# A change to a kernel

A Trainium2 kernel in raw Bass. Each change is traced through the code before it is run; then its result is given, and at the end why.

## The inputs

From the reference program:

~~~python
kernel_name = 'mk_seq_preln_d2_jaxref_r8_4d438c'
~~~

The reference program's inputs, by name, type and shape:

~~~text
L0_attn_query: float32 [8, 256, 256]
L0_attn_key: float32 [2, 256, 256]
L0_attn_value: float32 [2, 256, 256]
L0_attn_Wqkv: float32 [768, 256]
L0_attn_Wproj: float32 [256, 256]
L0_attn_bproj: float32 [256]
L0_ffn_select_weight: float32 [8, 256, 8]
L0_ffn_select_mean_diff: float32 [8, 256]
L0_ffn_imp_center: float32 [8]
L0_ffn_imp_slope: float32 [8]
L0_ffn_lora_update: float32 [8, 256, 8]
L0_ffn_lora_degen: float32 [8, 256, 8]
L0_ffn_bias_w: float32 [8, 256]
L0_ffn_debias_w: float32 [8, 256]
L1_attn_Wq: float32 [16, 256, 16]
L1_attn_bq: float32 [16, 16]
L1_attn_Wk: float32 [4, 256, 16]
L1_attn_bk: float32 [4, 16]
L1_attn_Wv: float32 [4, 256, 16]
L1_attn_bv: float32 [4, 16]
L1_ffn_router_w: float32 [32, 256]
L1_ffn_expert_bias: float32 [32]
L1_ffn_gate_w: float32 [32, 128, 256]
L1_ffn_up_w: float32 [32, 128, 256]
L1_ffn_down_w: float32 [32, 256, 128]
L1_ffn_shared_gate_w: float32 [128, 256]
L1_ffn_shared_up_w: float32 [128, 256]
L1_ffn_shared_down_w: float32 [256, 128]
~~~

## The kernel

This version passes the check below. Parts that the changes do not touch are left out, as marked.

~~~python
from contextlib import ExitStack
import numpy as np
import concourse.bass as bass
from concourse import mybir
ALU = mybir.AluOpType
ACT = mybir.ActivationFunctionType
AX = mybir.AxisListType
F32 = mybir.dt.float32
BF16 = mybir.dt.bfloat16
I32 = mybir.dt.int32
U32 = mybir.dt.uint32
P = 128
SEQS, SEQ, D = 8, 256, 256
TOKENS = SEQS * SEQ
TILES = TOKENS // P
KD = D // P
HEADS, HD = 16, 16
GROUPS = 4
HALVES = 2
HT = TILES // HALVES
HS = SEQS // HALVES
HTOK = TOKENS // HALVES
CHUNK = 512
CHUNKS = HTOK // CHUNK
CT = CHUNK // P
QT = SEQ // P
VW = HD + 1
PARTS = 3
STACK = 6 * HD
ROWS = STACK + 2
Q_PARTS = (0, 0, 1, 1, 0, 2)
K_PARTS = (0, 1, 0, 1, 2, 0)
EPS = 1e-5
NSEL, SELW, LORA = 8, 8, 8
FW = NSEL * SELW + NSEL + NSEL * LORA
MW = NSEL * LORA + NSEL
EXPERTS, INNER, TOPK = 32, 128, 4
MASKED = -1.0e30
BLOCKS = -(-(TOKENS * TOPK + EXPERTS * (P - 1)) // P)
BLOCKS += BLOCKS % 2
EW = 2 * KD * INNER + D
CLAMP = 7.0
P_RING = 4
LAG = 3
JOB_BANKS = 5
# ... lines 46 to 49 left out
FFN_JOBS = 2 * CHUNKS + HT // 2 + CHUNKS + HT // 2
JOB_F = 2 * CHUNKS + HT // 2
JOB_1 = JOB_F + FFN_JOBS
TURN = 6
RING_USES = []
# ... lines 55 to 60 left out
def ring_use(layer, b, s):
    return RING_USES.index((b, s))
UNITS = (
# ... lines 64 to 66 left out
DVE_STEPS = (15, 32)
def heads_of_kv(layer, h):
    return h if layer == 0 else h // (HEADS // GROUPS)
def two_block_kernel(nc, x_in, wqkv0, wproj, bproj, wffn, debias, wdown, center, slope,
                     wqkv1, bq1, bk1, bv1, router, ebias, wexp_in, out):
    ctx = ExitStack()
    with ctx:
        def sb(name, shape, dt=F32):
            return ctx.enter_context(nc.sbuf_tensor(name, shape, dt))
        def sem(name):
            return ctx.enter_context(nc.semaphore(name))
        def cut(whole, start, size, shape=None, **axes):
            part = whole[:, start:start + size]
            return part.rearrange(shape, **axes) if shape else part
# ... lines 81 to 85 left out
        attn_w = sb("attn_w", [P, KD * (3 * D + D + D + 2 * GROUPS * HD)])
        w0 = cut(attn_w, 0, KD * 3 * D, "p (k n) -> p k n", k=KD)
        wp = cut(attn_w, KD * 3 * D, KD * D, "p (k n) -> p k n", k=KD)
        w1 = cut(attn_w, KD * 4 * D, KD * (D + 2 * GROUPS * HD), "p (k n) -> p k n", k=KD)
        xb = cut(attn_w, 0, 2 * D, "p (b d) -> p b d", b=2)
        xbT = cut(attn_w, 2 * D, 2 * D, "p (b k t) -> p b k t", b=2, k=KD)
        gu = cut(attn_w, 4 * D, 4 * INNER, "p (b g i) -> p b g i", b=2, g=2)
        ge = cut(attn_w, 6 * D, 2 * INNER, "p (b i) -> p b i", b=2)
        hid = cut(attn_w, 6 * D + 2 * INNER, 2 * INNER, "p (b i) -> p b i", b=2)
# ... lines 95 to 107 left out
        ident = sb("ident", [P, P])
# ... lines 109 to 160 left out
        sg, su, se, sh = (cut(rowbuf, i * CHUNK, CHUNK) for i in range(4))
        slots_e = cut(rowbuf, 4 * CHUNK, te, tile_expert, t=TILES)
        turned_m = sb("turned_m", [P, HTOK])
        mT = turned_m[0:MW, :]
        sco = cut(turned_m, 0, te, tile_expert, t=TILES)
        sbi = cut(turned_m, te, te, tile_expert, t=TILES)
        wr = sb("wr", [P, KD, EXPERTS])
        wsh = sb("wsh", [P, EW])
        ebb = sb("ebb", [P, EXPERTS])
        iota32 = sb("iota32", [P, EXPERTS])
        iota_b = sb("iota_b", [1, BLOCKS])
        zero = sb("zero", [P, 64])
        before = sb("before", [P, P], BF16)
# ... lines 174 to 179 left out
        cnt = [cut(wd_all, i * EXPERTS, EXPERTS) for i in range(4)]
        eb_f = wd_all[0:1, 4 * EXPERTS:4 * EXPERTS + BLOCKS]
        cnti = [cut(bpb, i * EXPERTS, EXPERTS).bitcast(I32) for i in range(2)]
        slot = cut(bpb, 2 * EXPERTS, TILES * TOPK).bitcast(U32).rearrange("p (t k) -> p t k", t=TILES)
        eb_i = sb("eb_i", [1, BLOCKS], I32)
        YG = 8
        yg = cut(arena, 0, YG * D, "p (r d) -> p r d", r=YG)
        bank = [ctx.enter_context(nc.psum_tensor(f"bank{i}", [P, 512], F32)) for i in range(8)]
        unit_bank, st_bank, pv_bank, misc = bank[0:2], bank[2:5], bank[5:7], bank[7]
        scratch = [nc.dram_tensor(f"parts_dram{n}", [CHUNKS, PARTS, c, CHUNK], BF16, kind="Internal").ap()
                   for n, c in ((0, 2 * D), (1, D + GROUPS * HD))]
        xs = nc.dram_tensor("rows_by_expert", [BLOCKS * P, D], F32, kind="Internal").ap()
        ys = nc.dram_tensor("results_by_expert", [BLOCKS * P, D], F32, kind="Internal").ap()
# ... lines 193 to 200 left out
        act_step = sem("act_step")
# ... lines 202 to 225 left out
        selected = sem("selected")
        out_done = sem("out_done")
        xs_cleared = sem("xs_cleared")
        ones_placed = sem("ones_placed")
        qkv_loaded = sem("qkv_loaded")
        pvs_ready = [sem(f"pvs_ready{n}") for n in range(2)]
        divided = [sem(f"divided{n}") for n in range(2)]
# ... lines 233 to 245 left out
        blocks_ready = sem("blocks_ready")
        scattered = sem("scattered")
        moe_step = sem("moe_step")
        sgu_ready = sem("sgu_ready")
        sgu_clipped = sem("sgu_clipped")
        sexp_ready = sem("sexp_ready")
        shid_ready = sem("shid_ready")
        sdown_ready = sem("sdown_ready")
        sdown_added = sem("sdown_added")
        xb_loaded = [sem(f"xb_loaded{i}") for i in range(2)]
        xb_turned = sem("xb_turned")
        xbT_copied = sem("xbT_copied")
        gu_ready = sem("gu_ready")
        gu_clipped = sem("gu_clipped")
        ge_ready = sem("ge_ready")
        hid_step = sem("hid_step")
        hid_ready = sem("hid_ready")
        hid_turned = sem("hid_turned")
        hidT_copied = sem("hidT_copied")
        y_ready = sem("y_ready")
        yb_copied = sem("yb_copied")
        y_stored = [sem(f"y_stored{i}") for i in range(2)]
        gathered = [sem(f"gathered{i}") for i in range(8)]
        y_added = sem("y_added")
        RING = (4, 3)
        SPLITS = (SPLIT0, SPLIT1)
        LAYER_JOBS = (JOBS0, JOBS1)
        JOB0 = (0, JOB_1)
        JOBS = (len(JOBS0), JOB_1 + len(JOBS1))
        NORMS = (1, 2)
        QK_ROWS = (2 * D, D + GROUPS * HD)
        def pair_of(b, p):
            return b // 2 if isinstance(b, int) else (b - p) // 2
        def wide(row, n):
            return row.broadcast_to([P, n])
        def halves(w):
            return w.rearrange("(k p) n -> p k n", p=P)
        CONSTANTS = 13
        WEIGHTS = [
# ... lines 285 to 292 left out
        def _(sp):
            xr = x_in.rearrange("(t p) d -> p t d", p=P)
            sp.dma_start(x[:, 0:HT, :], xr[:, 0:HT, :]).then_inc(x_loaded, 16)
            sp.dma_start(w0[:, :, :], halves(wqkv0)).then_inc(qkv_loaded, 16)
            for dst, src in WEIGHTS:
                sp.dma_start(dst, src).then_inc(weights_loaded, 16)
            sp.wait_ge(x_loaded, 16)
            sp.dma_start(x[:, HT:TILES, :], xr[:, HT:TILES, :]).then_inc(x_loaded, 16)
            sp.wait_ge(constants_made, CONSTANTS)
            for n, kv in ((0, HEADS), (1, GROUPS)):
                rows = kv * HTOK // P
                for r in range(STACK, ROWS):
                    sp.dma_start(ks[n][r:r + 1, :, :], onesb[0:rows, :]).then_inc(ones_placed, 16)
            def restack(half, n):
                kv = HEADS if n == 0 else GROUPS
                per_chunk = len(SPLITS[n]) // CHUNKS
                for c in range(CHUNKS):
                    for i in range(per_chunk):
                        j = c * per_chunk + i
                        slot = j % RING[n]
                        rows = min(P, QK_ROWS[n] - i * P)
                        sp.wait_ge(low_ready[n], half * len(SPLITS[n]) + j + 1)
                        sp.dma_start(scratch[n][c, :, i * P:i * P + rows, :].rearrange("a r t -> r a t"),
                                     parts[0:rows, slot, :, :]).then_inc(saved[n][slot], 16)
                    for slot in range(RING[n]):
                        uses = len([j for j in range(len(SPLITS[n])) if j % RING[n] == slot])
                        upto = len([j for j in range((c + 1) * per_chunk) if j % RING[n] == slot])
                        sp.wait_ge(saved[n][slot], (half * uses + upto) * 16)
                    at = slice(c * CHUNK, (c + 1) * CHUNK)
                    for blk in range(6):
                        rows = slice(blk * HD, (blk + 1) * HD)
                        sp.dma_start(qs[rows, :, at],
                                     scratch[n][c, Q_PARTS[blk], 0:D, :].rearrange("(h d) t -> d h t", d=HD)
                                     ).then_inc(stacked[n][c], 16)
                        sp.dma_start(ks[n][rows, :, at],
                                     scratch[n][c, K_PARTS[blk], D:D + kv * HD, :]
                                     .rearrange("(h d) t -> d h t", d=HD)).then_inc(stacked[n][c], 16)
            def stack_maxima(half, n):
                for b in range(HS):
                    sp.wait_ge(negT_copied[n], half * HS + b + 1)
                    for part in range(2):
                        sp.dma_start(qs[STACK + part:STACK + part + 1, :, b * SEQ:(b + 1) * SEQ],
                                     negT[part * HEADS:(part + 1) * HEADS, :]).then_inc(neg_stacked[n], 16)
            for half in range(HALVES):
                restack(half, 0)
                stack_maxima(half, 0)
            sp.dma_start(xs.rearrange("(p r) (a c) -> p (r a) c", p=P, c=64),
                         zero[:, :].unsqueeze(1).broadcast_to([P, BLOCKS * D // 64, 64])).then_inc(xs_cleared, 16)
            for half in range(HALVES):
                restack(half, 1)
                stack_maxima(half, 1)
            sp.wait_ge(divided[1], SEQS * QT)
            sp.dma_start(arena[:, 0:EXPERTS * EW].rearrange("p (e w) -> p e w", e=EXPERTS),
                         wexp_in[:, 0:EXPERTS, :]).then_inc(experts_loaded, 16)
            sp.wait_ge(scattered, TILES * TOPK * 16)
            def load_block(b, p, again):
                if again:
                    sp.wait_ge(xb_turned, b - 1)
                sp.dma_start(xb[:, p, :], xs[bass.ds(b * P, P), :]).then_inc(xb_loaded[p], 16)
            load_block(0, 0, False)
            load_block(1, 1, False)
            with sp.Fori(1, BLOCKS // 2) as i:
                load_block(2 * i, 0, True)
                load_block(2 * i + 1, 1, True)
            outr = out.rearrange("(t p) d -> p t d", p=P)
            for t in range(0, TILES, 2):
                sp.wait_ge(y_added, (t + 2) * TOPK)
                sp.dma_start(outr[:, t:t + 2, :], x[:, t:t + 2, :]).then_inc(out_done, 16)
            sp.wait_ge(out_done, TILES // 2 * 16)
        @block.gpsimd
        def _(pool):
            pool.memset(ident[:, :], 0.0).then_inc(pool_step, 1)
            pool.memset(mask_s[:, :], 0.0).then_inc(pool_step, 1)
            pool.memset(mask_t[:, :], 0.0).then_inc(pool_step, 1)
            pool.memset(before[:, :], 1.0).then_inc(pool_step, 1)
            pool.memset(onesb[:, :], 1.0).then_inc(constants_made, 1)
            pool.memset(zero[:, :], 0.0).then_inc(constants_made, 1)
            pool.iota(iota32[:, :], [[1, EXPERTS]], base=0, channel_multiplier=0,
                      allow_small_or_imprecise_dtypes=True).then_inc(constants_made, 1)
            pool.memset(ones[:, :], 1.0).then_inc(constants_made, 1)
            for n in range(2):
                pool.memset(v[n][:, :, :, HD:VW], 1.0).then_inc(constants_made, 1)
            pool.iota(iota8[:, :], [[1, NSEL]], base=0, channel_multiplier=0,
                      allow_small_or_imprecise_dtypes=True).then_inc(constants_made, 1)
            pool.wait_ge(pool_step, 4)
            pool.affine_select(out=ident[:, :], in_=ident[:, :], compare_op=ALU.not_equal, fill=1.0, base=0,
                               pattern=[[-1, P]], channel_multiplier=1).then_inc(pool_step, 1)
            pool.affine_select(out=mask_s[:, :], in_=mask_s[:, :], compare_op=ALU.is_ge, fill=MASKED, base=0,
                               pattern=[[-1, P]], channel_multiplier=1).then_inc(constants_made, 1)
            pool.affine_select(out=mask_t[:, :], in_=mask_t[:, :], compare_op=ALU.is_ge, fill=MASKED, base=0,
                               pattern=[[1, P]], channel_multiplier=-1).then_inc(constants_made, 1)
            pool.affine_select(out=before[:, :], in_=before[:, :], compare_op=ALU.is_gt, fill=0.0, base=0,
                               pattern=[[1, P]], channel_multiplier=-1).then_inc(constants_made, 1)
            pool.wait_ge(pool_step, 5)
            pool.tensor_copy(identb[:, :], ident[:, :]).then_inc(constants_made, 1)
            def low_parts(half, n):
                for j, (c, kind) in enumerate(SPLITS[n]):
                    rows = GROUPS * HD if n == 1 and kind == "K0" else P
                    slot = j % RING[n]
                    pool.wait_ge(mid_ready[n], half * len(SPLITS[n]) + j + 1)
                    if rows < P:
                        pool.wait_ge(low_ready[n], half * len(SPLITS[n]) + j)
                    pool.tensor_tensor(parts[0:rows, slot, 2, :], rest[0:rows, slot, :],
                                       parts[0:rows, slot, 1, :], ALU.subtract).then_inc(low_ready[n], 1)
            for half in range(HALVES):
                low_parts(half, 0)
                pool.wait_ge(weights_loaded, 16 * len(WEIGHTS))
                pool.wait_ge(xn_ready[0], (half + 1) * HT)
                pool.tensor_tensor(x[:, bass.ds(half * HT, HT), :], x[:, bass.ds(half * HT, HT), :],
                                   bpb[:, :].unsqueeze(1).broadcast_to([P, HT, D]), ALU.add).then_inc(bias_added, 1)
            for half in range(HALVES):
                low_parts(half, 1)
            pool.iota(iota_b[:, :], [[1, BLOCKS]], base=0, channel_multiplier=0,
                      allow_small_or_imprecise_dtypes=True).then_inc(pool_step, 1)
            pool.wait_ge(xs_cleared, 16)
            pool.wait_ge(slots_ready, 1)
            for t in range(TILES):
                for k in range(TOPK):
                    pool.indirect_dma_start(xs, bass.IndirectOffsetOnAxis(ap=slot[:, t, k:k + 1], axis=0),
                                            xn4[:, t, :], None).then_inc(scattered, 16)
            for p in range(2):
                pool.wait_ge(y_stored[p], BLOCKS // 2 * 16)
            for n in range(TILES * TOPK):
                t, k = divmod(n, TOPK)
                if n >= YG:
                    pool.wait_ge(y_added, n - YG + 1)
                pool.indirect_dma_start(yg[:, n % YG, :], None, ys,
                                        bass.IndirectOffsetOnAxis(ap=slot[:, t, k:k + 1], axis=0)
                                        ).then_inc(gathered[n % YG], 16)
        @block.scalar
        def _(act):
            def deviation(half, n, k):
                act.wait_ge(var_ready[n], half * NORMS[n] + k + 1)
                act.activation(sd[:, 0:HT], var[:, 0:HT], ACT.Sqrt).then_inc(sd_ready[n], 1)
            def split(half, n):
                count = len(SPLITS[n])
                def middle(j):
                    rows = GROUPS * HD if n == 1 and SPLITS[n][j][1] == "K0" else P
                    job = JOB0[n] + LAYER_JOBS[n].index(SPLITS[n][j])
                    act.wait_ge(job_done[n], half * JOBS[n] + job + 1)
                    act.activation(parts[0:rows, j % RING[n], 1, :], rest[0:rows, j % RING[n], :],
                                   ACT.Copy).then_inc(mid_ready[n], 1)
# ... lines 435 to 455 left out
            def copy_maxima(half, n, b):
                act.wait_ge(negT_ready[n], half * HS + b + 1)
                act.activation(negT[:, :], misc[0:2 * HEADS, 0:SEQ // 2].bitcast(BF16), ACT.Copy
                               ).then_inc(negT_copied[n], 1)
            def copy_sums(half, n, b, k):
                act.wait_ge(pv_ready[n], (half * HS + b) * HEADS + 8 * (k + 1))
                if b > 0 or half > 0:
                    act.wait_ge(turned_back[n], (half * HS + b) * QT)
                act.activation(pvs[:, 2 * k:2 * k + 2, :].rearrange("p g q -> p (g q)"), pv_bank[k][:, :], ACT.Copy
                               ).then_inc(pvs_ready[n], 1)
# ... lines 466 to 488 left out
            for half in range(HALVES):
# ... lines 490 to 495 left out
                act.wait_ge(logit_ready, half + 1)
                act.activation(sc[1][:, :, :], sc[0][:, :, :], ACT.Exp, scale=-1.0).then_inc(gate_exp_ready, 1)
                deviation(half, 1, 1)
                split(half, 1)
# ... lines 500 to 502 left out
            act.wait_ge(route_ready, 1)
            act.activation(sbi, sp1, ACT.Exp).then_inc(route_act, 1)
            act.wait_ge(route_ready, 2)
            act.activation(sp1, sbi, ACT.Ln).then_inc(route_act, 1)
            act.wait_ge(route_ready, 3)
            act.activation(sco, sbi, ACT.Sqrt).then_inc(route_act, 1)
            for c in range(TOKENS // CHUNK):
                act.wait_ge(sgu_clipped, c + 1)
                act.activation(se, sg, ACT.Exp, scale=-1.0).then_inc(sexp_ready, 1)
            def copy_xbT(b, p):
                act.wait_ge(xb_turned, b + 1)
                act.activation(xbT[:, p, :, :].rearrange("p k t -> p (k t)"), bank[p][:, 0:D], ACT.Copy
                               ).then_inc(xbT_copied, 1)
            def gate_exp(b, p):
                act.wait_ge(gu_clipped, b + 1)
                act.activation(ge[:, p, :], gu[:, p, 0, :], ACT.Exp, scale=-1.0).then_inc(ge_ready, 1)
            def store_y(b, p, again):
                act.wait_ge(y_ready, b + 1)
                if again:
                    act.wait_ge(y_stored[p], pair_of(b, p) * 16)
                act.activation(yb[:, p, :], bank[6 + p][:, 0:D], ACT.Copy).then_inc(yb_copied, 1)
                act.wait_ge(yb_copied, b + 1)
                act.dma_start(ys[bass.ds(b * P, P), :], yb[:, p, :]).then_inc(y_stored[p], 16)
            def act_step(s, p):
                copy_xbT(s, p)
                gate_exp(s - 1, 1 - p)
                store_y(s - 3, 1 - p, True)
            copy_xbT(0, 0)
            copy_xbT(1, 1)
            gate_exp(0, 0)
            copy_xbT(2, 0)
            gate_exp(1, 1)
            copy_xbT(3, 1)
            gate_exp(2, 0)
            store_y(0, 0, False)
            copy_xbT(4, 0)
            gate_exp(3, 1)
            store_y(1, 1, False)
            act_step(5, 1)
            with act.Fori(3, BLOCKS // 2) as i:
                act_step(2 * i, 0)
                act_step(2 * i + 1, 1)
            gate_exp(BLOCKS - 1, 1)
            for b in range(BLOCKS - 3, BLOCKS):
                store_y(b, b % 2, True)
        @block.tensor
        def _(pe):
            pe.wait_ge(constants_made, CONSTANTS)
            pe.wait_ge(ones_placed, 64)
            pe.wait_ge(qkv_loaded, 16)
            def transposes(half, n, job, norm, c, k):
                pe.wait_ge(xn_ready[n], half * NORMS[n] * HT + norm * HT + (c + 1) * CT)
                for t in range(CT):
                    ins = pe.transpose(bank[job % JOB_BANKS][:, t * P:(t + 1) * P],
                                       xn[:, c * CT + t, k * P:(k + 1) * P], ident[:, :])
                ins.then_inc(job_ready[n], 1)
            def bank_free(half, n, job, first):
                if job - first >= JOB_BANKS:
                    pe.wait_ge(job_done[n], half * JOBS[n] + job - JOB_BANKS + 1)
# ... lines 562 to 605 left out
            def turn_maxima(half, n, b):
                pe.wait_ge(neg_ready[n], half * HS + b + 1)
                for qt in range(QT):
                    ins = pe.transpose(misc[0:2 * HEADS, qt * P // 2:(qt + 1) * P // 2].bitcast(BF16),
                                       neg[:, qt, :, :].rearrange("p a h -> p (a h)"), identb[:, :])
                ins.then_inc(negT_ready[n], 1)
            def wait_ring(half, n, r):
                if r < 3:
                    return
                b, s = RING_USES[r - 3]
                if s < HEADS:
                    pe.wait_ge(exp_ready[n], half * HS * HEADS + b * HEADS + s + 1)
                else:
                    pe.wait_ge(divided[n], (half * HS + b) * 2 + s - HEADS + 1)
# ... lines 620 to 655 left out
            def turn_back(half, n, b):
                pe.wait_ge(pvs_ready[n], (half * HS + b + 1) * 2)
                for qt in range(QT):
                    r = ring_use(n, b, HEADS + qt)
                    wait_ring(half, n, r)
                    for grp in range(4):
                        ins = pe.transpose(st_bank[r % 3][:, grp * P:(grp + 1) * P],
                                           pvs[:, grp, qt * P:(qt + 1) * P], ident[:, :])
                    ins.then_inc(turned_back[n], 1)
# ... lines 665 to 771 left out
            def ranks():
                pe.wait_ge(chosen_ready, 1)
                all_c = chosen[:, :, :].rearrange("p t e -> p (t e)")
                for t in range(1, TILES):
                    pe.matmul(bank[7][:, t * EXPERTS:te], onesb[:, :], all_c[:, 0:te - t * EXPERTS],
                              start=(t == 1), stop=False, skip_group_check=True)
                pe.matmul(bank[7][:, :], before[:, :], all_c, start=False, stop=True, skip_group_check=True)
                for t in range(TILES):
                    ins = pe.matmul(bank[5][:, 0:EXPERTS], onesb[:, :], chosen[:, t, :],
                                    start=(t == 0), stop=(t == TILES - 1))
                ins.then_inc(ranks_ready, 1)
            def shared_up(c):
                if c >= 1:
                    pe.wait_ge(sgu_clipped, c)
                for j in range(2):
                    for k in range(KD):
                        at0 = k * 2 * INNER + j * INNER
                        ins = pe.matmul(bank[j][:, :], wsh[:, at0:at0 + INNER],
                                        xnT4[:, k, c * CHUNK:(c + 1) * CHUNK], start=(k == 0), stop=(k == KD - 1))
                ins.then_inc(sgu_ready, 1)
            def shared_down(c):
                pe.wait_ge(shid_ready, c + 1)
                for j in range(2):
                    n = 2 * c + j
                    if n >= 2:
                        pe.wait_ge(sdown_added, n - 1)
                    for t in range(2):
                        at0 = (2 * j + t) * P
                        ins = pe.matmul(bank[2 + j][:, t * D:(t + 1) * D], sh[:, at0:at0 + P],
                                        wsh[:, 2 * KD * INNER:EW], start=True, stop=True)
                    ins.then_inc(sdown_ready, 1)
# ... lines 803 to 806 left out
            pe.wait_ge(experts_loaded, 16)
            pe.wait_ge(blocks_ready, 1)
            pe.wait_ge(sdown_added, TOKENS // CHUNK * 2)
            def turn_block(b, p, again):
                pe.wait_ge(xb_loaded[p], (pair_of(b, p) + 1) * 16)
                if again:
                    pe.wait_ge(xbT_copied, b - 1)
                for k in range(KD):
                    ins = pe.transpose(bank[p][:, k * P:(k + 1) * P], xb[:, p, k * P:(k + 1) * P], ident[:, :])
                ins.then_inc(xb_turned, 1)
            def expert_of(b):
                return pe.value_load(eb_i[0:1, bass.ds(b, 1)], min_val=0, max_val=EXPERTS - 1)
            def gate_up(b, p, again):
                e = expert_of(b)
                pe.wait_ge(xbT_copied, b + 1)
                if again:
                    pe.wait_ge(gu_clipped, b - 1)
                for k in range(KD):
                    ins = pe.matmul(bank[2 + p][:, 0:2 * INNER], xbT[:, p, k, :],
                                    arena[:, bass.ds(e * EW + k * 2 * INNER, 2 * INNER)],
                                    start=(k == 0), stop=(k == KD - 1))
                ins.then_inc(gu_ready, 1)
            def turn_hidden(b, p, again):
                pe.wait_ge(hid_ready, b + 1)
                if again:
                    pe.wait_ge(hidT_copied, b - 1)
                pe.transpose(bank[4 + p][:, 0:P], hid[:, p, :], ident[:, :]).then_inc(hid_turned, 1)
            def down(b, p, again):
                e = expert_of(b)
                pe.wait_ge(hidT_copied, b + 1)
                if again:
                    pe.wait_ge(yb_copied, b - 1)
                pe.matmul(bank[6 + p][:, 0:D], hidT[:, p, :], arena[:, bass.ds(e * EW + 2 * KD * INNER, D)],
                          start=True, stop=True).then_inc(y_ready, 1)
            def pe_step(s, p):
                turn_block(s, p, True)
                gate_up(s - 1, 1 - p, True)
                turn_hidden(s - 2, p, True)
                down(s - 3, 1 - p, True)
            for s in range(6):
                turn_block(s, s % 2, s >= 2)
                if s >= 1:
                    gate_up(s - 1, (s - 1) % 2, s >= 3)
                if s >= 2:
                    turn_hidden(s - 2, s % 2, s >= 4)
                if s >= 3:
                    down(s - 3, (s - 3) % 2, s >= 5)
            with pe.Fori(3, BLOCKS // 2) as i:
                pe_step(2 * i, 0)
                pe_step(2 * i + 1, 1)
            for s in range(BLOCKS, BLOCKS + 3):
                if s - 1 < BLOCKS:
                    gate_up(s - 1, (s - 1) % 2, True)
                if s - 2 < BLOCKS:
                    turn_hidden(s - 2, s % 2, True)
                down(s - 3, (s - 3) % 2, True)
        @block.vector
        def _(dve):
            for qt in range(2):
# ... lines 866 to 868 left out
            def step(half, n, ins):
                steps[0] += 1
                ins.then_inc(dve_step[n], 1)
                dve.wait_ge(dve_step[n], half * DVE_STEPS[n] + steps[0])
            def norm(half, n, k):
# ... lines 874 to 878 left out
                step(half, n, ins)
                dve.tensor_scalar(var[:, 0:HT], mv[:, 0:HT, 1], EPS, None, ALU.add).then_inc(var_ready[n], 1)
                dve.wait_ge(sd_ready[n], half * NORMS[n] + k + 1)
                step(half, n, dve.reciprocal(rstd[:, 0:HT], sd[:, 0:HT]))
                for t in range(HT):
                    dve.tensor_scalar(xn[:, t, :], x[:, half * HT + t, :], mv[:, t, 0:1], rstd[:, t:t + 1],
                                      ALU.subtract, ALU.mult).then_inc(xn_ready[n], 1)
            def turn_copy(half, n, job, c, k):
                dve.wait_ge(job_ready[n], half * JOBS[n] + job + 1)
                dve.tensor_copy(xnT[:, k, c * CHUNK:(c + 1) * CHUNK], bank[job % JOB_BANKS][:, :]
                                ).then_inc(job_done[n], 1)
# ... lines 890 to 924 left out
            def unit(half, n, b, u):
                qt, h0, nh, nk = UNITS[n][u]
                i = b * len(UNITS[n]) + u
                dve.wait_ge(unit_ready[n], half * HS * len(UNITS[n]) + i + 1)
                dve.tensor_reduce(mx[:, qt, h0:h0 + nh],
                                  unit_bank[i % 2][:, 0:nh * nk].rearrange("p (h k) -> p h k", h=nh),
                                  AX.X, ALU.max).then_inc(unit_done[n], 1)
            def minus_maxima(half, n, b):
                dve.wait_ge(unit_done[n], (half * HS + b + 1) * len(UNITS[n]))
                step(half, n, dve.tensor_scalar(neg[:, :, 0, :], mx[:, :, :], -1.0, None, ALU.mult))
                dve.scalar_tensor_tensor(out=neg[:, :, 1, :], in0=mx[:, :, :], scalar=-1.0, in1=neg[:, :, 0, :],
                                         op0=ALU.mult, op1=ALU.subtract).then_inc(neg_ready[n], 1)
# ... lines 937 to 973 left out
            def add_pairs(half, job):
                for i in range(HT // 2):
                    dve.wait_ge(job_ready[1], half * JOBS[1] + job + 1)
                    xb = x[:, bass.ds(half * HT + 2 * i, 2), :]
                    dve.tensor_tensor(xb, xb, bank[job % JOB_BANKS][:, :].rearrange("p (t d) -> p t d", t=2),
                                      ALU.add).then_inc(job_done[1], 1)
                    job += 1
                dve.wait_ge(job_done[1], half * JOBS[1] + job)
            def out_project(half):
                dve.wait_ge(bias_added, HALVES)
                dve.wait_ge(divided[0], SEQS * QT)
                dve.tensor_copy(xn[:, :, :], ctx0[:, bass.ds(half * HS, HS), :, :, :]
                                .rearrange("p s q h d -> p (s q) (h d)")).then_inc(rows_moved, 1)
                for c in range(CHUNKS):
                    for k in range(KD):
                        turn_copy(half, 1, c * KD + k, c, k)
                add_pairs(half, CHUNKS * KD)
# ... lines 991 to 1006 left out
                def row(t):
                    return t[:, :].unsqueeze(2).broadcast_to(wide)
                def col(t):
                    return t[:, :].unsqueeze(1).broadcast_to(wide)
# ... lines 1011 to 1079 left out
            def then(ins):
                moe_steps[0] += 1
                ins.then_inc(moe_step, 1)
                dve.wait_ge(moe_step, moe_steps[0])
# ... lines 1084 to 1155 left out
                then(dve.tensor_tensor(over, cnt[2][0:1, :].unsqueeze(1).broadcast_to(be),
                                       iota_b[:, rows].unsqueeze(2).broadcast_to(be), ALU.is_le))
                then(dve.tensor_reduce(eb_f[:, rows], over, AX.X, ALU.add))
            dve.tensor_scalar(eb_i[:, :], eb_f[:, :], float(EXPERTS - 1), None, ALU.min).then_inc(blocks_ready, 1)
            for c in range(TOKENS // CHUNK):
                dve.wait_ge(sgu_ready, c + 1)
                if c:
                    dve.wait_ge(sexp_ready, c)
                dve.tensor_scalar(sg, bank[0][:, :], CLAMP, -CLAMP, ALU.min, ALU.max)
                dve.tensor_scalar(su, bank[1][:, :], CLAMP, -CLAMP, ALU.min, ALU.max).then_inc(sgu_clipped, 1)
                dve.wait_ge(sgu_clipped, c + 1)
                then(dve.tensor_tensor(su, sg, su, ALU.mult))
                dve.wait_ge(sexp_ready, c + 1)
                then(dve.tensor_scalar(se, se, 1.0, None, ALU.add))
                then(dve.reciprocal(se, se))
                dve.tensor_tensor(sh, su, se, ALU.mult).then_inc(shid_ready, 1)
                for j in range(2):
                    dve.wait_ge(sdown_ready, 2 * c + j + 1)
                    xt = x[:, c * CT + 2 * j:c * CT + 2 * j + 2, :]
                    dve.tensor_tensor(xt, xt, bank[2 + j][:, :].rearrange("p (t d) -> p t d", t=2), ALU.add
                                      ).then_inc(sdown_added, 1)
            def clip(b, p):
                dve.wait_ge(gu_ready, b + 1)
                dve.tensor_scalar(gu[:, p, :, :].rearrange("p g i -> p (g i)"), bank[2 + p][:, 0:2 * INNER],
                                  CLAMP, -CLAMP, ALU.min, ALU.max).then_inc(gu_clipped, 1)
            def hidden(b, p):
                dve.wait_ge(ge_ready, b + 1)
                dve.tensor_tensor(gu[:, p, 1, :], gu[:, p, 0, :], gu[:, p, 1, :], ALU.mult)
                dve.tensor_scalar(ge[:, p, :], ge[:, p, :], 1.0, None, ALU.add).then_inc(hid_step, 1)
                dve.wait_ge(hid_step, 2 * b + 1)
                dve.reciprocal(ge[:, p, :], ge[:, p, :]).then_inc(hid_step, 1)
                dve.wait_ge(hid_step, 2 * b + 2)
                dve.tensor_tensor(hid[:, p, :], gu[:, p, 1, :], ge[:, p, :], ALU.mult).then_inc(hid_ready, 1)
            def copy_hidden(b, p):
                dve.wait_ge(hid_turned, b + 1)
                dve.tensor_copy(hidT[:, p, :], bank[4 + p][:, 0:P]).then_inc(hidT_copied, 1)
            def dve_step_moe(s, p):
                clip(s - 1, 1 - p)
                hidden(s - 1, 1 - p)
                copy_hidden(s - 2, p)
            clip(0, 0)
            hidden(0, 0)
            for s in range(2, 6):
                dve_step_moe(s, s % 2)
            with dve.Fori(3, BLOCKS // 2) as i:
                dve_step_moe(2 * i, 0)
                dve_step_moe(2 * i + 1, 1)
            dve_step_moe(BLOCKS, 0)
            copy_hidden(BLOCKS - 1, 1)
            for n in range(TILES * TOPK):
                t, k = divmod(n, TOPK)
                dve.wait_ge(gathered[n % YG], (n // YG + 1) * 16)
                if k:
                    dve.wait_ge(y_added, n)
                dve.scalar_tensor_tensor(out=x[:, t, :], in0=yg[:, n % YG, :], scalar=pk[1][:, t, k:k + 1],
                                         in1=x[:, t, :], op0=ALU.mult, op1=ALU.add).then_inc(y_added, 1)
_SHAPES = "inputs as laid out below"
def _layout(i):
    a = {n: np.asarray(v) for n, v in i.items()}
    qkv = a["L0_attn_Wqkv"].reshape(HEADS, 3, HD, D).transpose(3, 1, 0, 2).reshape(D, 3 * D)
    def flat(w):
        return w.transpose(1, 0, 2).reshape(w.shape[1], -1)
    ffn = np.concatenate([flat(a["L0_ffn_select_weight"]), a["L0_ffn_select_mean_diff"].T,
                          flat(a["L0_ffn_lora_update"])], axis=1)
    down = np.concatenate([a["L0_ffn_lora_degen"].transpose(0, 2, 1).reshape(NSEL * LORA, D), a["L0_ffn_bias_w"]])
    qkv1 = np.concatenate([flat(a["L1_attn_Wq"]), flat(a["L1_attn_Wk"]), flat(a["L1_attn_Wv"])], axis=1)
    def halves(w):
        return w.reshape(w.shape[0], INNER, KD, P).transpose(0, 3, 2, 1)
# ... lines 1224 to 1226 left out
    gu = np.concatenate([halves(gate), halves(up)], axis=3).reshape(EXPERTS + 1, P, 2 * KD * INNER)
# ... lines 1228 to 1233 left out
def kernel(**inputs):
# ... lines 1235 to 1238 left out
    for n, a in enumerate(_layout(inputs)):
        a = np.ascontiguousarray(a)
        arrays[f"in_{n}"] = a
        args.append(nc.dram_tensor(f"in_{n}", a.shape, mybir.dt.from_np(a.dtype), kind="ExternalInput").ap())
    args.append(nc.dram_tensor("out", (TOKENS, D), F32, kind="ExternalOutput").ap())
# ... lines 1244 to 1248 left out
~~~

## The check

Each version is built for the chip and then run in the instruction-level simulator with its race detector on. The run must end, and the outputs must be finite and agree with the reference within bounds. A version can fail by a data race, a semaphore race, a deadlock, NaN or inf, wrong values, a read of memory that it has not written, or a refusal by the build. The simulator fills memory that was never written with NaN and refuses most reads of bytes that still belong to an earlier tile.

## Change 1, to the kernel above

~~~diff
--- before.py
+++ after.py
@@ -37,7 +37,8 @@
 EXPERTS, INNER, TOPK = 32, 128, 4
 MASKED = -1.0e30
 BLOCKS = -(-(TOKENS * TOPK + EXPERTS * (P - 1)) // P)
-BLOCKS += BLOCKS % 2
+BLOCKS += -BLOCKS % 4
+FEWEST = TOKENS * TOPK // P // 4
 EW = 2 * KD * INNER + D
 CLAMP = 7.0
 P_RING = 4
@@ -87,7 +88,6 @@
         w0 = cut(attn_w, 0, KD * 3 * D, "p (k n) -> p k n", k=KD)
         wp = cut(attn_w, KD * 3 * D, KD * D, "p (k n) -> p k n", k=KD)
         w1 = cut(attn_w, KD * 4 * D, KD * (D + 2 * GROUPS * HD), "p (k n) -> p k n", k=KD)
-        xb = cut(attn_w, 0, 2 * D, "p (b d) -> p b d", b=2)
         xbT = cut(attn_w, 2 * D, 2 * D, "p (b k t) -> p b k t", b=2, k=KD)
         gu = cut(attn_w, 4 * D, 4 * INNER, "p (b g i) -> p b g i", b=2, g=2)
         ge = cut(attn_w, 6 * D, 2 * INNER, "p (b i) -> p b i", b=2)
@@ -164,6 +164,7 @@
         mT = turned_m[0:MW, :]
         sco = cut(turned_m, 0, te, tile_expert, t=TILES)
         sbi = cut(turned_m, te, te, tile_expert, t=TILES)
+        xb = cut(turned_m, 0, 4 * D, "p (b d) -> p b d", b=4)
         wr = sb("wr", [P, KD, EXPERTS])
         wsh = sb("wsh", [P, EW])
         ebb = sb("ebb", [P, EXPERTS])
@@ -182,6 +183,7 @@
         cnti = [cut(bpb, i * EXPERTS, EXPERTS).bitcast(I32) for i in range(2)]
         slot = cut(bpb, 2 * EXPERTS, TILES * TOPK).bitcast(U32).rearrange("p (t k) -> p t k", t=TILES)
         eb_i = sb("eb_i", [1, BLOCKS], I32)
+        trips_i = sb("trips_i", [1, 2], I32)
         YG = 8
         yg = cut(arena, 0, YG * D, "p (r d) -> p r d", r=YG)
         bank = [ctx.enter_context(nc.psum_tensor(f"bank{i}", [P, 512], F32)) for i in range(8)]
@@ -248,11 +250,11 @@
         moe_step = sem("moe_step")
         sgu_ready = sem("sgu_ready")
         sgu_clipped = sem("sgu_clipped")
-        sexp_ready = sem("sexp_ready")
+        stanh_ready = sem("stanh_ready")
         shid_ready = sem("shid_ready")
         sdown_ready = sem("sdown_ready")
         sdown_added = sem("sdown_added")
-        xb_loaded = [sem(f"xb_loaded{i}") for i in range(2)]
+        xb_loaded = [sem(f"xb_loaded{i}") for i in range(4)]
         xb_turned = sem("xb_turned")
         xbT_copied = sem("xbT_copied")
         gu_ready = sem("gu_ready")
@@ -276,6 +278,9 @@
         QK_ROWS = (2 * D, D + GROUPS * HD)
         def pair_of(b, p):
             return b // 2 if isinstance(b, int) else (b - p) // 2
+        def block_trips(eng):
+            eng.wait_ge(blocks_ready, 1)
+            return eng.value_load(trips_i[0:1, 1:2], min_val=0, max_val=BLOCKS // 4 - FEWEST) + FEWEST
         def wide(row, n):
             return row.broadcast_to([P, n])
         def halves(w):
@@ -345,15 +350,15 @@
             sp.dma_start(arena[:, 0:EXPERTS * EW].rearrange("p (e w) -> p e w", e=EXPERTS),
                          wexp_in[:, 0:EXPERTS, :]).then_inc(experts_loaded, 16)
             sp.wait_ge(scattered, TILES * TOPK * 16)
-            def load_block(b, p, again):
+            def load_block(b, i, p, again):
                 if again:
-                    sp.wait_ge(xb_turned, b - 1)
+                    sp.wait_ge(xb_turned, b - 3)
                 sp.dma_start(xb[:, p, :], xs[bass.ds(b * P, P), :]).then_inc(xb_loaded[p], 16)
-            load_block(0, 0, False)
-            load_block(1, 1, False)
-            with sp.Fori(1, BLOCKS // 2) as i:
-                load_block(2 * i, 0, True)
-                load_block(2 * i + 1, 1, True)
+            for b in range(8):
+                load_block(b, b // 4, b % 4, b >= 4)
+            with sp.Fori(2, block_trips(sp)) as i:
+                for j in range(4):
+                    load_block(4 * i + j, i, j, True)
             outr = out.rearrange("(t p) d -> p t d", p=P)
             for t in range(0, TILES, 2):
                 sp.wait_ge(y_added, (t + 2) * TOPK)
@@ -410,8 +415,9 @@
                 for k in range(TOPK):
                     pool.indirect_dma_start(xs, bass.IndirectOffsetOnAxis(ap=slot[:, t, k:k + 1], axis=0),
                                             xn4[:, t, :], None).then_inc(scattered, 16)
+            trips = block_trips(pool)
             for p in range(2):
-                pool.wait_ge(y_stored[p], BLOCKS // 2 * 16)
+                pool.wait_ge(y_stored[p], trips * 32)
             for n in range(TILES * TOPK):
                 t, k = divmod(n, TOPK)
                 if n >= YG:
@@ -508,14 +514,14 @@
             act.activation(sco, sbi, ACT.Sqrt).then_inc(route_act, 1)
             for c in range(TOKENS // CHUNK):
                 act.wait_ge(sgu_clipped, c + 1)
-                act.activation(se, sg, ACT.Exp, scale=-1.0).then_inc(sexp_ready, 1)
+                act.activation(se, sg, ACT.Tanh, scale=0.5).then_inc(stanh_ready, 1)
             def copy_xbT(b, p):
                 act.wait_ge(xb_turned, b + 1)
                 act.activation(xbT[:, p, :, :].rearrange("p k t -> p (k t)"), bank[p][:, 0:D], ACT.Copy
                                ).then_inc(xbT_copied, 1)
-            def gate_exp(b, p):
+            def gate_tanh(b, p):
                 act.wait_ge(gu_clipped, b + 1)
-                act.activation(ge[:, p, :], gu[:, p, 0, :], ACT.Exp, scale=-1.0).then_inc(ge_ready, 1)
+                act.activation(ge[:, p, :], gu[:, p, 0, :], ACT.Tanh, scale=0.5).then_inc(ge_ready, 1)
             def store_y(b, p, again):
                 act.wait_ge(y_ready, b + 1)
                 if again:
@@ -523,28 +529,22 @@
                 act.activation(yb[:, p, :], bank[6 + p][:, 0:D], ACT.Copy).then_inc(yb_copied, 1)
                 act.wait_ge(yb_copied, b + 1)
                 act.dma_start(ys[bass.ds(b * P, P), :], yb[:, p, :]).then_inc(y_stored[p], 16)
-            def act_step(s, p):
+            def act_step(s, p, first=8):
                 copy_xbT(s, p)
-                gate_exp(s - 1, 1 - p)
-                store_y(s - 3, 1 - p, True)
-            copy_xbT(0, 0)
-            copy_xbT(1, 1)
-            gate_exp(0, 0)
-            copy_xbT(2, 0)
-            gate_exp(1, 1)
-            copy_xbT(3, 1)
-            gate_exp(2, 0)
-            store_y(0, 0, False)
-            copy_xbT(4, 0)
-            gate_exp(3, 1)
-            store_y(1, 1, False)
-            act_step(5, 1)
-            with act.Fori(3, BLOCKS // 2) as i:
-                act_step(2 * i, 0)
-                act_step(2 * i + 1, 1)
-            gate_exp(BLOCKS - 1, 1)
-            for b in range(BLOCKS - 3, BLOCKS):
-                store_y(b, b % 2, True)
+                if first >= 1:
+                    gate_tanh(s - 1, 1 - p)
+                if first >= 3:
+                    store_y(s - 3, 1 - p, first >= 5)
+            for s in range(8):
+                act_step(s, s % 2, s)
+            trips = block_trips(act)
+            with act.Fori(2, trips) as i:
+                for j in range(4):
+                    act_step(4 * i + j, j % 2)
+            end = trips * 4
+            gate_tanh(end - 1, 1)
+            for j in range(3):
+                store_y(end - 3 + j, (1 + j) % 2, True)
         @block.tensor
         def _(pe):
             pe.wait_ge(constants_made, CONSTANTS)
@@ -807,12 +807,13 @@
             pe.wait_ge(experts_loaded, 16)
             pe.wait_ge(blocks_ready, 1)
             pe.wait_ge(sdown_added, TOKENS // CHUNK * 2)
-            def turn_block(b, p, again):
-                pe.wait_ge(xb_loaded[p], (pair_of(b, p) + 1) * 16)
+            def turn_block(b, i, q, again):
+                p = q % 2
+                pe.wait_ge(xb_loaded[q], (i + 1) * 16)
                 if again:
                     pe.wait_ge(xbT_copied, b - 1)
                 for k in range(KD):
-                    ins = pe.transpose(bank[p][:, k * P:(k + 1) * P], xb[:, p, k * P:(k + 1) * P], ident[:, :])
+                    ins = pe.transpose(bank[p][:, k * P:(k + 1) * P], xb[:, q, k * P:(k + 1) * P], ident[:, :])
                 ins.then_inc(xb_turned, 1)
             def expert_of(b):
                 return pe.value_load(eb_i[0:1, bass.ds(b, 1)], min_val=0, max_val=EXPERTS - 1)
@@ -838,28 +839,28 @@
                     pe.wait_ge(yb_copied, b - 1)
                 pe.matmul(bank[6 + p][:, 0:D], hidT[:, p, :], arena[:, bass.ds(e * EW + 2 * KD * INNER, D)],
                           start=True, stop=True).then_inc(y_ready, 1)
-            def pe_step(s, p):
-                turn_block(s, p, True)
-                gate_up(s - 1, 1 - p, True)
-                turn_hidden(s - 2, p, True)
-                down(s - 3, 1 - p, True)
-            for s in range(6):
-                turn_block(s, s % 2, s >= 2)
-                if s >= 1:
-                    gate_up(s - 1, (s - 1) % 2, s >= 3)
-                if s >= 2:
-                    turn_hidden(s - 2, s % 2, s >= 4)
-                if s >= 3:
-                    down(s - 3, (s - 3) % 2, s >= 5)
-            with pe.Fori(3, BLOCKS // 2) as i:
-                pe_step(2 * i, 0)
-                pe_step(2 * i + 1, 1)
-            for s in range(BLOCKS, BLOCKS + 3):
-                if s - 1 < BLOCKS:
-                    gate_up(s - 1, (s - 1) % 2, True)
-                if s - 2 < BLOCKS:
-                    turn_hidden(s - 2, s % 2, True)
-                down(s - 3, (s - 3) % 2, True)
+            def pe_step(s, i, q, first=8):
+                p = q % 2
+                turn_block(s, i, q, first >= 2)
+                if first >= 1:
+                    gate_up(s - 1, 1 - p, first >= 3)
+                if first >= 2:
+                    turn_hidden(s - 2, p, first >= 4)
+                if first >= 3:
+                    down(s - 3, 1 - p, first >= 5)
+            for s in range(8):
+                pe_step(s, s // 4, s % 4, s)
+            trips = block_trips(pe)
+            with pe.Fori(2, trips) as i:
+                for j in range(4):
+                    pe_step(4 * i + j, i, j)
+            end = trips * 4
+            gate_up(end - 1, 1, True)
+            turn_hidden(end - 2, 0, True)
+            down(end - 3, 1, True)
+            turn_hidden(end - 1, 1, True)
+            down(end - 2, 0, True)
+            down(end - 1, 1, True)
         @block.vector
         def _(dve):
             for qt in range(2):
@@ -1156,19 +1157,20 @@
                 then(dve.tensor_tensor(over, cnt[2][0:1, :].unsqueeze(1).broadcast_to(be),
                                        iota_b[:, rows].unsqueeze(2).broadcast_to(be), ALU.is_le))
                 then(dve.tensor_reduce(eb_f[:, rows], over, AX.X, ALU.add))
+            then(dve.tensor_scalar(trips_i[:, 0:1], cnt[2][0:1, EXPERTS - 1:EXPERTS], float(3 - 4 * FEWEST), None, ALU.add))
+            then(dve.tensor_scalar(trips_i[:, 1:2], trips_i[:, 0:1], 2, None, ALU.logical_shift_right))
             dve.tensor_scalar(eb_i[:, :], eb_f[:, :], float(EXPERTS - 1), None, ALU.min).then_inc(blocks_ready, 1)
             for c in range(TOKENS // CHUNK):
                 dve.wait_ge(sgu_ready, c + 1)
                 if c:
-                    dve.wait_ge(sexp_ready, c)
+                    dve.wait_ge(stanh_ready, c)
                 dve.tensor_scalar(sg, bank[0][:, :], CLAMP, -CLAMP, ALU.min, ALU.max)
                 dve.tensor_scalar(su, bank[1][:, :], CLAMP, -CLAMP, ALU.min, ALU.max).then_inc(sgu_clipped, 1)
                 dve.wait_ge(sgu_clipped, c + 1)
-                then(dve.tensor_tensor(su, sg, su, ALU.mult))
-                dve.wait_ge(sexp_ready, c + 1)
-                then(dve.tensor_scalar(se, se, 1.0, None, ALU.add))
-                then(dve.reciprocal(se, se))
-                dve.tensor_tensor(sh, su, se, ALU.mult).then_inc(shid_ready, 1)
+                then(dve.scalar_tensor_tensor(out=su, in0=sg, scalar=0.5, in1=su, op0=ALU.mult, op1=ALU.mult))
+                dve.wait_ge(stanh_ready, c + 1)
+                dve.scalar_tensor_tensor(out=sh, in0=se, scalar=1.0, in1=su, op0=ALU.add, op1=ALU.mult
+                                         ).then_inc(shid_ready, 1)
                 for j in range(2):
                     dve.wait_ge(sdown_ready, 2 * c + j + 1)
                     xt = x[:, c * CT + 2 * j:c * CT + 2 * j + 2, :]
@@ -1179,29 +1181,29 @@
                 dve.tensor_scalar(gu[:, p, :, :].rearrange("p g i -> p (g i)"), bank[2 + p][:, 0:2 * INNER],
                                   CLAMP, -CLAMP, ALU.min, ALU.max).then_inc(gu_clipped, 1)
             def hidden(b, p):
+                dve.scalar_tensor_tensor(out=gu[:, p, 1, :], in0=gu[:, p, 0, :], scalar=0.5, in1=gu[:, p, 1, :],
+                                         op0=ALU.mult, op1=ALU.mult).then_inc(hid_step, 1)
+                dve.wait_ge(hid_step, b + 1)
                 dve.wait_ge(ge_ready, b + 1)
-                dve.tensor_tensor(gu[:, p, 1, :], gu[:, p, 0, :], gu[:, p, 1, :], ALU.mult)
-                dve.tensor_scalar(ge[:, p, :], ge[:, p, :], 1.0, None, ALU.add).then_inc(hid_step, 1)
-                dve.wait_ge(hid_step, 2 * b + 1)
-                dve.reciprocal(ge[:, p, :], ge[:, p, :]).then_inc(hid_step, 1)
-                dve.wait_ge(hid_step, 2 * b + 2)
-                dve.tensor_tensor(hid[:, p, :], gu[:, p, 1, :], ge[:, p, :], ALU.mult).then_inc(hid_ready, 1)
+                dve.scalar_tensor_tensor(out=hid[:, p, :], in0=ge[:, p, :], scalar=1.0, in1=gu[:, p, 1, :],
+                                         op0=ALU.add, op1=ALU.mult).then_inc(hid_ready, 1)
             def copy_hidden(b, p):
                 dve.wait_ge(hid_turned, b + 1)
                 dve.tensor_copy(hidT[:, p, :], bank[4 + p][:, 0:P]).then_inc(hidT_copied, 1)
-            def dve_step_moe(s, p):
+            def dve_step_moe(s, p, first=8):
                 clip(s - 1, 1 - p)
+                if first >= 2:
+                    copy_hidden(s - 2, p)
                 hidden(s - 1, 1 - p)
-                copy_hidden(s - 2, p)
-            clip(0, 0)
-            hidden(0, 0)
-            for s in range(2, 6):
-                dve_step_moe(s, s % 2)
-            with dve.Fori(3, BLOCKS // 2) as i:
-                dve_step_moe(2 * i, 0)
-                dve_step_moe(2 * i + 1, 1)
-            dve_step_moe(BLOCKS, 0)
-            copy_hidden(BLOCKS - 1, 1)
+            for s in range(1, 8):
+                dve_step_moe(s, s % 2, s)
+            trips = block_trips(dve)
+            with dve.Fori(2, trips) as i:
+                for j in range(4):
+                    dve_step_moe(4 * i + j, j % 2)
+            end = trips * 4
+            dve_step_moe(end, 0)
+            copy_hidden(end - 1, 1)
             for n in range(TILES * TOPK):
                 t, k = divmod(n, TOPK)
                 dve.wait_ge(gathered[n % YG], (n // YG + 1) * 16)
~~~

### Trace

1. The diff in order.
 - `BLOCKS += -BLOCKS % 4`, new `FEWEST`.
 - `xb` moves from `attn_w` (2 slots) to `turned_m` columns 0 to 4*D (4 slots).
 - New `trips_i` [1, 2] I32.
 - `sexp_ready` becomes `stanh_ready`; `xb_loaded` grows to 4 semaphores.
 - New `block_trips(eng)`, used on SP, Pool, ACT, PE and DVE.
 - `load_block`, `turn_block` and `pe_step` take slots 0 to 3; loops become runtime trips of four blocks.
 - Pool waits `y_stored[p]` at `trips * 32`.
 - Exp gates become Tanh with scale 0.5, for both the shared expert and the blocks.
 - DVE writes `trips_i`; the shared expert uses two fused instructions; `hidden` is rewritten with one `hid_step` per block; `dve_step_moe` puts `copy_hidden` before `hidden`.

2. Constants. TOKENS*TOPK = 8192, and 32*127 = 4064; 12256/128 rounds up to 96. Then -96 % 4 = 0, so BLOCKS stays 96 and BLOCKS//4 = 24. FEWEST = 8192//128//4 = 16. The real total of blocks lies from 64 to 95, so ceil(total/4) is 16 to 24. The offset is 0 to 8, which matches `max_val=BLOCKS // 4 - FEWEST` = 8.

3. Is the trip count computed rightly? `over` compares `cnt[2]` with `iota_b` by is_le, and the sum over experts gives the expert of a block, so `cnt[2][31]` is the total. Adding 3 - 64 = -61 gives 3 to 34, exact in float and written as I32. A logical shift by 2 of an I32 operand works on raw bits: for total 64, 3>>2 = 0; for 95, 34>>2 = 8. Both writes sit in `then`, which waits `moe_step`, and `blocks_ready` is incremented by the following instruction. Every `block_trips` waits `blocks_ready` at 1, so the loads of `trips_i` are ordered.

4. Does `xb` in `turned_m` collide? te = 16*32 = 512, so `sco` and `sbi` fill columns 0 to 1023, and `xb` takes all 1024. SP loads only after `sp.wait_ge(scattered, TILES * TOPK * 16)`, which follows `slots_ready`. ACT's use of `sco` and `sbi` precedes routing. The remaining DVE routing reads, and the home of `over`, are in omitted lines, so they are not guessed at.

5. Ring of four `xb` slots. Block 4 goes to slot 0 and waits `xb_turned` >= 1, block 0 turned. Block 8 (i=2, j=0) waits 5, block 4 turned. A middle block 41 waits 38, block 37 turned. PE waits `xb_loaded[q]` at (i+1)*16: block 8 waits 48, the third load of slot 0. Load b+4 cannot be issued until block b is turned, so one DMA is in flight per semaphore. Closed by `sp.wait_ge(xb_turned, b - 3)`.

6. PE and ACT loops. Steps 0 to 7 are unrolled, Fori begins at 2, so block 8 follows block 7. With trips = 16, end = 64: the tail runs gate_up(63), turn_hidden(62), down(61), turn_hidden(63), down(62), down(63). ACT's tail runs gate_tanh(63), then stores 61, 62, 63 with parities 1, 0, 1. Stores per parity are 2*trips, so `y_stored[p]` ends at trips*32, the value that Pool awaits. The parities agree because end is a multiple of four.

7. Can the new DVE order deadlock? At step s DVE runs clip(s-1), copy_hidden(s-2), hidden(s-1). copy_hidden(s-2) needs PE's turn_hidden(s-2), which needs hidden(s-2) from DVE's step s-1. PE issues gate_up(s-1) before turn_hidden(s-2), and gate_up(s-1) needs only ACT's copy of s-1 and clip(s-3). No cycle forms. For overwriting `hid[p]`, copy_hidden(b-2) has already waited for `hid_turned` of that block.

8. Shared expert. `sg` and `su` are written, then `dve.wait_ge(sgu_clipped, c + 1)` precedes the product. `then` orders `su`, and `stanh_ready` orders `se`. Algebra: 0.5*g*u*(tanh(g/2)+1) = g*u*sigmoid(g). All operands are SBUF tensors at one start partition, one being an immediate. That part is ordered.

9. Now `hidden(b)`. Its first instruction is
 `dve.scalar_tensor_tensor(out=gu[:, p, 1, :], in0=gu[:, p, 0, :], scalar=0.5, in1=gu[:, p, 1, :], ...)`,
 and `dve.wait_ge(ge_ready, b + 1)` now comes after it. Who writes `gu[:, p]`? `clip(b, p)`, on the same engine, which increments `gu_clipped`. What orders clip's write before this read? Formerly `ge_ready` did: ACT increments it only after waiting for `gu_clipped` at b+1, so the wait proved that clip had completed. The move takes that proof away.

10. Run it by hand. First call, `dve_step_moe(1, 1, 1)`: clip(0, 0) waits `gu_ready` >= 1 and writes gu slot 0; `first >= 2` is false, so there is no copy; hidden(0, 0) at once reads gu slot 0, both halves. There is no wait between the two instructions. `hid_step` is waited on only after the read.

11. Does the interposed copy save later blocks? At s = 2: clip(1, 0's partner slot 1), then `copy_hidden(0, 0)` waits `hid_turned` >= 1, then hidden(1, 1). `hid_turned` 1 comes from PE turning hid of block 0, which depends on hidden(0), not on clip(1). The copy increments `hidT_copied`, but DVE does not wait on it. So from s = 2 the wait proves nothing about clip(s-1) either. At a middle step 41 the same three instructions stand, with `hid_turned` >= 40. One intervening instruction may cover the lag on silicon, but no semaphore orders the access, and block 0 has not even that.

12. Is engine order enough? The Trainium skill's page on VectorE: DVE Perf Modes states that the DRAIN does not make a same-engine read-after-write safe, and that a following op reading the tail of what the previous one wrote can see stale columns; a semaphore removes it. The kernel's own shared path places `dve.wait_ge(sgu_clipped, c + 1)` for just this pair, and `step` and `then` wait after each dependent write. Nothing in the routed path stands in for it: `gu_clipped` is awaited only by ACT and PE.

13. Remaining places. The second instruction in `hidden` is ordered by `hid_step` >= b+1 and `ge_ready`. ACT's read of `gu[:, p, 0, :]` does not overlap the write of `gu[:, p, 1, :]`. For slot reuse, clip(b+2) follows hidden(b), whose `ge_ready` wait proves ACT's read done. Values would be right if the order held.

14. Weighing. The loop counts, ring and trip count hold as far as printed lines show; omitted routing lines leave a small doubt over `turned_m`. The unordered write and read of `gu` occurs on every schedule from block 0 onwards, and any stale value would only follow from it. The forecast is a data race between clip's write of `gu` and the first instruction of `hidden`.

Verdict before the run: it fails with a data race (chance of passing: 4 in 100).

### Result

The version failed with a data race.

~~~text
RaceCondition: Single-core race (core 0)
READ(attn_w) without proper synchronization with prior op WRITE(attn_w) which is DVE instruction #845, but this READ is only synchronized with DVE instructions through #844.
Prior Instruction I-8453 : DVE TensorScalarPtr wait:S[gu_ready]>=1 out=[dt.float32@attn_w_set+1024:[[2816, 128], [1, 256]]] in=[dt.float32@bank2_set:[[512, 128], [1, 256]], 7, -7] op0=AluOpType.min reverse0=False op1=AluOpType.max reverse1=False apply_transpose=False is_tensor_scalar_addr=False is_scalar_tensor_tensor=False is_tensor_tensor_scan=False negate_second_output=False  update:S[gu_clipped]++1
Current Instruction I-8454 : DVE TensorScalarPtr out=[dt.float32@attn_w_set+1152:[[2816, 128], [1, 128]]] in=[dt.float32@attn_w_set+1024:[[2816, 128], [1, 128]], 0.5, dt.float32@attn_w_set+1152:[[2816, 128], [1, 128]]] op0=AluOpType.mult reverse0=False op1=AluOpType.mult reverse1=False apply_transpose=False is_tensor_scalar_addr=False is_scalar_tensor_tensor=True is_tensor_tensor_scan=False negate_second_output=False  update:S[hid_step]++1
~~~

## Trying a fix

Steps 9 to 12 found this. Instruction #845 (I-8453) is `clip(0, 0)` writing `gu` at `attn_w_set+1024`; I-8454 is the first of `hidden(0, 0)`, synchronized only through #844. The read needs a `gu_clipped` wait at `b + 1`; placing it in `hidden` serves every call.

~~~diff
--- before.py
+++ after.py
@@ -1182,4 +1182,5 @@
                                   CLAMP, -CLAMP, ALU.min, ALU.max).then_inc(gu_clipped, 1)
             def hidden(b, p):
+                dve.wait_ge(gu_clipped, b + 1)
                 dve.scalar_tensor_tensor(out=gu[:, p, 1, :], in0=gu[:, p, 0, :], scalar=0.5, in1=gu[:, p, 1, :],
                                          op0=ALU.mult, op1=ALU.mult).then_inc(hid_step, 1)
~~~

Block b's `clip` makes increment `b + 1` of `gu_clipped` just before `hidden(b, p)`, so the wait proves that write done and cannot deadlock. The shared path already waits on `sgu_clipped`. The early product and Tanh stay in place. The runtime loops, the tail and Pool's `trips * 32` wait have not yet been exercised, and omitted lines leave some doubt over `turned_m`; the printed order nevertheless supports a pass. Chance of passing: 85 in 100.

The patched version passed the check.

The added wait cures the fault: it orders `clip`'s write before the product at every call. The run confirms that the race is gone and no further failure shows on these inputs; the patched version was not run on a chip. Tanh, the ring of four and the runtime trips stay. It gives up only the freedom to start the product before `clip` completes. Other routings, with other trip counts, were not run.

## Why change 1 failed

The rule that decides, from the message and the VectorE page of the Trainium skill: a read of what an earlier DVE instruction wrote needs a semaphore wait or an explicit drain, since queue order alone does not prove the write finished. Before the change `dve.wait_ge(ge_ready, b + 1)` ahead of the product gave that proof through ACT. The page measures stale reads of a scalar operand and of a tile's tail. Here the reads begin at columns 0 and 128 of the 256 written, so harm on a chip is unclear and not run.

The trace in hindsight. Steps 9 and 10 decided it: the moved `ge_ready` wait and the first call, `dve_step_moe(1, 1, 1)`. Recounted: `xb` and te*2 both come to 1024 columns, the trip offset runs 0 to 8, block 41 waits 38, and `copy_hidden` at step 41 waits 40. Step 12 cites the stale tail; the second input of the product does run to the last column that `clip` wrote, but it starts 128 columns before the end. The step's conclusion rests on the missing semaphore alone, and it holds. Steps 4 and 14 left `turned_m` open because of omitted routing lines; the patched version keeps that move and passed, so the check found no fault there on these inputs. The trace named no second fault.

To carry over. When a wait on another engine is moved below a DVE instruction, check whether that wait also proved that an earlier write of the same DVE queue had finished, and what now orders that write before the read.
